# A change to a kernel

A Trainium2 kernel in raw Bass. Each change is traced through the code before it is run; then its result is given, and at the end why.

## The inputs

From the reference program:

~~~python
kernel_name = 'mk_dlrm_tower_d1_rec_r8_6a60c3'
~~~

The reference program's inputs, by name, type and shape:

~~~text
dense_ctx: float32 [512, 16]
ids: int32 [512, 39]
tbl_0: float32 [125000, 16]
tbl_1: float32 [1000, 16]
tbl_2: float32 [1000, 16]
tbl_3: float32 [1250, 16]
tbl_4: float32 [1250, 16]
tbl_5: float32 [1000, 16]
tbl_6: float32 [125000, 16]
tbl_7: float32 [125000, 16]
tbl_8: float32 [1250, 16]
tbl_9: float32 [1250, 16]
tbl_10: float32 [12500, 16]
tbl_11: float32 [1000, 16]
tbl_12: float32 [12500, 16]
tbl_13: float32 [125000, 16]
tbl_14: float32 [1250, 16]
tbl_15: float32 [1250, 16]
tbl_16: float32 [1000, 16]
tbl_17: float32 [1250, 16]
tbl_18: float32 [125000, 16]
tbl_19: float32 [1000, 16]
tbl_20: float32 [1000, 16]
tbl_21: float32 [1000, 16]
tbl_22: float32 [12500, 16]
tbl_23: float32 [1250, 16]
tbl_24: float32 [1250, 16]
tbl_25: float32 [1250, 16]
tbl_26: float32 [125000, 16]
tbl_27: float32 [1250, 16]
tbl_28: float32 [1000, 16]
tbl_29: float32 [125000, 16]
tbl_30: float32 [125000, 16]
tbl_31: float32 [12500, 16]
tbl_32: float32 [12500, 16]
tbl_33: float32 [1250, 16]
tbl_34: float32 [125000, 16]
tbl_35: float32 [1250, 16]
tbl_36: float32 [1000, 16]
tbl_37: float32 [1000, 16]
tbl_38: float32 [12500, 16]
W_top1: float32 [400, 512]
b_top1: float32 [512]
W_top2: float32 [512, 256]
b_top2: float32 [256]
W_top3: float32 [256, 1]
L0_rec_f0: float32 [1521, 128]
L0_rec_f1: float32 [4992, 128]
L0_rec_f2: float32 [4992, 128]
~~~

## The kernel

This version passes the check below.

~~~python
import numpy as np
import concourse.bass as bass
from concourse import mybir
from contextlib import ExitStack
B, F, D, M = 512, 39, 16, 128
P = 128
BLOCKS = B // P
TB = P // D
CHUNKS = 4
TILES = 4
CPOS = TILES * P
CB = TILES * TB
SH = 3
NT = 7
NSHIFT = (F + 1) // 2
FR = F + 1
PR = SH * FR
XR = SH * (NT - 1) + PR
NR = 4
STORES = -(-XR // F)
BPOS = P * D
FG = 4
NG = 10
ZF = TB * F
ZC = ZF + TB
PAD = 2 * TB
H1, H2 = 512, 256
DC = 16
def fields(g):
    return range(FG * g, min(FG * (g + 1), F))
ACT_GROUPS = [0, 2, 4, 5, 7, 9]
DVE_GROUPS = [1, 3, 6, 8]
NA, ND = len(ACT_GROUPS), len(DVE_GROUPS)
DVE_FIELDS = sum(len(fields(g)) for g in DVE_GROUPS)
POOL_GROUPS = 4
FOLDS = POOL_GROUPS
YA = 3
SUMS = 5
SLOTS = TILES * NG
Z_G = 3
ZOUT_G = 4
SUM_G = {1: 0, 3: 1, 4: 2, 6: 3, 8: 4, 9: 5}
T_SLOT = {(2, 30): 0, (2, 32): 1, (2, 35): 2, (2, 37): 3}
X0T_SLOT = 8
PROD_SLOT = {9 + 5 * t // 2: t for t in range(NT)}
L0_SLOT = {14 + 5 * t // 2: t for t in range(NT)}
X1_SLOT = 31
EARLY = 16
def slots_back(k, n, back):
    return divmod(k * SLOTS + n - back, SLOTS)
def program(nc, ids, tables, w0a, w0b, w1, w2, wt1, bt1, wt2, bt2, wt3, ctx_t, ident_d, mask_d, x0d, out):
    f32 = mybir.dt.float32
    f32r = mybir.dt.float32r
    i32 = mybir.dt.int32
    ALU = mybir.AluOpType
    ACT = mybir.ActivationFunctionType
    AX = mybir.AxisListType
    stack = ExitStack()
    with stack:
        def sb(name, shape, dt=f32):
            return stack.enter_context(nc.sbuf_tensor(name, shape, dt))
        def pb(name):
            return stack.enter_context(nc.psum_tensor(name, [P, 512], f32))
        def sem(name):
            return stack.enter_context(nc.semaphore(name))
        w1h = sb("w1h", [P, F, M], f32r)
        w1l = sb("w1l", [P, F, M], f32r)
        w2s = sb("w2s", [P, F, M])
        z_all = sb("z_all", [P, F, PAD + B])
        w1raw = z_all[:, :, :].rearrange("p f b -> p (f b)")[:, 0:F * M]
        w0braw = z_all[0:PR, :, :].rearrange("p f b -> p (f b)")[:, F * M:F * M + NT * M]
        w0s = sb("w0s", [PR, NT, M])
        x1h = sb("x1h", [P, 2, CPOS], f32r)
        x1l = sb("x1l", [P, 2, CPOS], f32r)
        xs = sb("xs", [F, P, D])
        ident = sb("ident", [P, P])
        mask = sb("mask", [P, TB])
        bdiag = sb("bdiag", [P, TILES, ZC])
        x0t = sb("x0t", [P, 2, TILES, F + 1])
        cur1 = sb("cur1", [P, TILES, M])
        acc = sb("acc", [P, 2, 2, M])
        fold = sb("fold", [P, 2, FG * M])
        out0 = sb("out0", [P, B])
        out1 = sb("out1", [P, PAD + B])
        idx = sb("idx", [P, F], i32)
        b1c = sb("b1c", [P, H1 // P])
        b2c = sb("b2c", [P, H2 // P])
        w3c = sb("w3c", [P, H2 // P])
        ctx_sb = sb("ctx_sb", [DC, B])
        yrow = sb("yrow", [1, B])
        arena = sb("arena", [P, 6256])
        prod = arena[:, 0:3072].rearrange("p (s f m) -> p s f m", s=NA, f=FG)
        rep = arena[0:PR, 3072:3584]
        z = arena[0:PR, 3584:5632].rearrange("p (s n) -> p s n", s=NR)
        emb = arena[:, 5632:5632 + F * D].rearrange("p (f d) -> p f d", d=D)
        wt1_sb = arena[:, 3072:5120].rearrange("p (k n) -> p k n", k=4)
        wt2_sb = arena[:, 2048:3072].rearrange("p (k n) -> p k n", k=4)
        h1 = arena[:, 0:2048].rearrange("p (k n) -> p k n", k=4)
        out2 = arena[:, 5632:6144]
        h2 = fold
        ya = [pb(f"ya{i}") for i in range(YA)]
        yd = [pb("yd0"), pb("yd1")]
        c0 = pb("c0")
        misc = [pb("misc0"), pb("misc1")]
        first_banks = [ya[0], yd[0], ya[1], yd[1]]
        mlp_banks = [*ya, c0]
        idx_in = sem("idx_in")
        const_in = sem("const_in")
        w1_in = sem("w1_in")
        late_in = sem("late_in")
        wt1_in = sem("wt1_in")
        wt2_in = sem("wt2_in")
        emb_in = sem("emb_in")
        out_done = sem("out_done")
        startup = sem("startup")
        w0_ready = sem("w0_ready")
        w1h_ready = sem("w1h_ready")
        w1l_ready = sem("w1l_ready")
        emb_used = sem("emb_used")
        t_start = sem("t_start")
        gather_start = sem("gather_start")
        misc_full = sem("misc_full")
        misc_free = sem("misc_free")
        xs_ready = sem("xs_ready")
        x0t_ready = sem("x0t_ready")
        x0d_done = sem("x0d_done")
        rep_in = sem("rep_in")
        roll_in = [sem(f"roll_in{i}") for i in range(NR)]
        z_ready = sem("z_ready")
        l0_done = sem("l0_done")
        x1_hi = sem("x1_hi")
        x1_ready = sem("x1_ready")
        ya_full = sem("ya_full")
        yd_full = sem("yd_full")
        prod_ready = sem("prod_ready")
        acc_step = sem("acc_step")
        fold_step = sem("fold_step")
        bdiag_ready = sem("bdiag_ready")
        sum_step = sem("sum_step")
        cur1_ready = sem("cur1_ready")
        z_in = sem("z_in")
        o2_full = sem("o2_full")
        o2_ready = sem("o2_ready")
        h1_full = sem("h1_full")
        h1_ready = sem("h1_ready")
        h2_full = sem("h2_full")
        h2_ready = sem("h2_ready")
        y_full = sem("y_full")
        y_ready = sem("y_ready")
        block = stack.enter_context(nc.Block())
        def uses(last):
            order = []
            for k in range(CHUNKS):
                for n in range(SLOTS):
                    if n % NG == Z_G:
                        order.append(("z", k, n // NG))
                    if (k, n) in T_SLOT and not last:
                        order.append(("t", T_SLOT[k, n]))
                    if n == X0T_SLOT and not (last and k == CHUNKS - 1):
                        order.append(("x0t", k))
            return {what: n for n, what in enumerate(order)}
        USES = {False: uses(False), True: uses(True)}
        assert len(USES[False]) % 2 == 0
        def misc_use(bt, last, *what):
            n = 5 + USES[last][what]
            return bt * len(USES[False]) + n, misc[n % 2]
        LAST_USE = len(USES[False]) * (BLOCKS - 1) + 5 + len(USES[True])
        def rolled(k, t):
            return (k * NT + t) % NR, (k * NT + t) // NR
        @block.sync
        def _(sp):
            sp.dma_start(idx[:], ids[0:P, :]).then_inc(idx_in, 16)
            sp.dma_start(ident[:], ident_d).then_inc(const_in, 16)
            sp.dma_start(mask[:], mask_d).then_inc(const_in, 16)
            sp.dma_start(w0s[:].rearrange("p t m -> p (t m)"), w0a).then_inc(const_in, 16)
            sp.dma_start(w0braw, w0b).then_inc(const_in, 16)
            sp.dma_start(w1raw.rearrange("p (f m) -> p f m", m=M), w1.rearrange("(f g) m -> g f m", g=M)).then_inc(w1_in, 16)
            sp.dma_start(w2s[:], w2.rearrange("(f g) m -> g f m", g=M)).then_inc(late_in, 16)
            sp.dma_start(b1c[:], bt1).then_inc(late_in, 16)
            sp.dma_start(b2c[:], bt2).then_inc(late_in, 16)
            sp.dma_start(w3c[:], wt3).then_inc(late_in, 16)
            sp.dma_start(ctx_sb[:], ctx_t).then_inc(late_in, 16)
            def store_x0(bt, first, n):
                if first == 0:
                    sp.wait_ge(xs_ready, bt * 4 + 4)
                for row in range(0, XR, F):
                    rows = min(F, XR - row)
                    sp.dma_start(x0d[row:row + rows, bass.ds(bt * BPOS + first * D, n * D)],
                                 xs[0:rows, first:first + n, :].rearrange("p b d -> p (b d)")).then_inc(x0d_done, 16)
            def load_rolled(bt, k, c, first=False):
                cols = bass.ds(bt * BPOS + k * CPOS, CPOS)
                if not first:
                    sp.wait_ge(z_ready, c * NT)
                for j in range(SH):
                    sp.dma_start(rep[j * FR:(j + 1) * FR, :], x0d[0:FR, cols]).then_inc(rep_in, 16)
                for t in range(NT):
                    slot = rolled(k, t)[0]
                    if not (first and t < NR):
                        sp.wait_ge(l0_done, c * NT + t - NR + 1)
                    sp.dma_start(z[:, slot, :], x0d[SH * t:SH * t + PR, cols]).then_inc(roll_in[slot], 16)
            def next_indices(b):
                sp.wait_ge(emb_in, b * (16 * F))
                sp.dma_start(idx[:], ids[bass.ds(b * P, P), :]).then_inc(idx_in, 16)
            store_x0(0, 0, CB)
            sp.wait_ge(x0d_done, 16 * STORES)
            load_rolled(0, 0, 0, first=True)
            store_x0(0, CB, P - CB)
            sp.wait_ge(x0d_done, 2 * 16 * STORES)
            next_indices(1)
            def block_body(bt, following):
                for k in range(CHUNKS - 1):
                    load_rolled(bt, k + 1, bt * CHUNKS + (k + 1))
                if following > 1:
                    next_indices(bt + 2)
                if following > 0:
                    store_x0(bt + 1, 0, P)
                    sp.wait_ge(x0d_done, (bt + 3) * (16 * STORES))
                    load_rolled(bt + 1, 0, bt * CHUNKS + CHUNKS)
            with sp.Fori(0, BLOCKS - 2) as bt:
                block_body(bt, 2)
            block_body(BLOCKS - 2, 1)
            block_body(BLOCKS - 1, 0)
            sp.wait_ge(x1_ready, BLOCKS * CHUNKS)
            sp.dma_start(wt1_sb[:, 0:3, :], wt1[0:3 * P, :].rearrange("(k p) n -> p k n", p=P)).then_inc(wt1_in, 16)
            sp.dma_start(wt1_sb[0:DC, 3, :], wt1[3 * P:3 * P + DC, :]).then_inc(wt1_in, 16)
            sp.wait_ge(cur1_ready, BLOCKS * 16 + 2)
            sp.dma_start(wt2_sb, wt2.rearrange("(k p) n -> p k n", p=P)).then_inc(wt2_in, 16)
            sp.wait_ge(y_ready, 1)
            sp.dma_start(out.rearrange("b o -> o b"), yrow[:]).then_inc(out_done, 16)
            sp.wait_ge(out_done, 16)
        @block.gpsimd
        def _(pool):
            def gather(f):
                nc.gpsimd.indirect_dma_start(emb[:, f, :], None, tables[f],
                                             bass.IndirectOffsetOnAxis(ap=idx[:, f:f + 1], axis=0)).then_inc(emb_in, 16)
            pool.wait_ge(idx_in, 16)
            for f in range(F):
                gather(f)
            pool.wait_ge(idx_in, 32)
            pool.wait_ge(emb_used, 1)
            for f in range(EARLY):
                gather(f)
            def tile_sum(tau, q, extra):
                s = q % 2
                total = fold[:, s, :]
                base = (tau + 1) * FOLDS
                def group(j):
                    return prod[:, j, :, :].rearrange("p f m -> p (f m)")
                extra()
                pool.wait_ge(prod_ready, tau * NA + (YA + 2))
                pool.wait_ge(cur1_ready, tau + 1)
                nc.gpsimd.tensor_tensor(total, group(0), group(1), ALU.add).then_inc(fold_step, 1)
                for j in range(2, POOL_GROUPS):
                    extra()
                    pool.wait_ge(prod_ready, tau * NA + (YA + j + 1))
                    pool.wait_ge(fold_step, base + j - 1)
                    nc.gpsimd.tensor_tensor(total, total, group(j), ALU.add).then_inc(fold_step, 1)
                extra()
                pool.wait_ge(fold_step, base + POOL_GROUPS - 1)
                nc.gpsimd.tensor_tensor(fold[:, s, 0:2 * M], fold[:, s, 0:2 * M], fold[:, s, 2 * M:4 * M],
                                        ALU.add).then_inc(fold_step, 1)
            def block_body(bt, following):
                rest = list(range(EARLY, F)) if following > 0 else []
                early = list(range(EARLY)) if following > 1 else []
                for t in range(CHUNKS * TILES):
                    if t == 12 and early:
                        pool.wait_ge(idx_in, bt * 16 + 48)
                        pool.wait_ge(emb_used, bt + 2)
                        pool.sem_inc(gather_start, 1)
                        rest = early
                    def extra():
                        if rest:
                            gather(rest.pop(0))
                    tile_sum(bt * 16 + t, t % TILES, extra)
            with pool.Fori(0, BLOCKS - 2) as bt:
                block_body(bt, 2)
            block_body(BLOCKS - 2, 1)
            block_body(BLOCKS - 1, 0)
        @block.scalar
        def _(act):
            act.sem_inc(misc_free, 2)
            act.sem_inc(prod_ready, YA)
            act.wait_ge(w1_in, 16)
            nc.scalar.activation(w1h[:].rearrange("p f m -> p (f m)"), w1raw, ACT.Copy).then_inc(w1h_ready, 1)
            def t_out(n, j, use):
                bank = use[1]
                act.wait_ge(misc_full, use[0] + 1)
                nc.scalar.activation(xs[:, :, 4 * j:4 * j + 4], bank[0:F, :].rearrange("p (d b) -> p b d", d=4), ACT.Copy)\
                    .then_inc(xs_ready, 1)
                act.wait_ge(xs_ready, n)
                act.sem_inc(misc_free, 1)
            def x0t_out(c, par, use, first=False):
                act.wait_ge(misc_full, use[0] + 1)
                if not first:
                    act.wait_ge(acc_step, c * (TILES * DVE_FIELDS) + (1 - TILES) * DVE_FIELDS)
                nc.scalar.activation(x0t[:, par, :, 0:F], use[1][:, 0:TILES * F].rearrange("p (q f) -> p q f", f=F),
                                     ACT.Copy).then_inc(x0t_ready, 1)
                act.wait_ge(x0t_ready, c + 1)
                act.sem_inc(misc_free, 1)
            def x1_hi_out(c, par):
                act.wait_ge(l0_done, c * NT + NT)
                nc.scalar.activation(x1h[:, par, :], c0[:], ACT.Copy).then_inc(x1_hi, 1)
            def z_out(col, use, cnt):
                act.wait_ge(misc_full, use[0] + 1)
                bank = use[1]
                nc.scalar.activation(z_all[:, :, bass.ds(col, TB)].rearrange("p f b -> p b f"),
                                     bank[:, 0:ZF].rearrange("p (b f) -> p b f", f=F), ACT.Copy).then_inc(z_in, 1)
                nc.scalar.activation(out1[:, bass.ds(col, TB)], bank[:, ZF:ZC], ACT.Copy).then_inc(z_in, 1)
                act.wait_ge(z_in, cnt)
                act.sem_inc(misc_free, 1)
            def products(tau, k, q, j):
                g = ACT_GROUPS[j]
                n = tau * NA + j
                bank = ya[j % YA]
                act.wait_ge(ya_full, n + 1)
                if j < POOL_GROUPS:
                    act.wait_ge(fold_step, tau * FOLDS + max(j, 1))
                else:
                    act.wait_ge(sum_step, tau * SUMS + 2 * (j - POOL_GROUPS + 1))
                for i, f in enumerate(fields(g)):
                    last = nc.scalar.activation(prod[:, j, i, :], bank[:, i * M:(i + 1) * M], ACT.Copy,
                                                scale=x0t[:, k % 2, q, f:f + 1])
                last.then_inc(prod_ready, 1)
            for j in range(4):
                t_out(j + 1, j, (j, first_banks[j]))
            x0t_out(0, 0, (4, misc[0]), first=True)
            x1_hi_out(0, 0)
            def block_body(bt, last):
                for k in range(CHUNKS):
                    ahead = not (last and k == CHUNKS - 1)
                    c = bt * CHUNKS + k
                    par = (k + 1) % 2
                    for n in range(SLOTS):
                        q, g = divmod(n, NG)
                        tau = bt * 16 + (k * TILES + q)
                        if g == ZOUT_G:
                            z_out(bt * P + (k * TILES + q) * TB, misc_use(bt, last, "z", k, q), tau * 2 + 2)
                        if not last and slots_back(k, n, 1) in T_SLOT:
                            j = T_SLOT[slots_back(k, n, 1)]
                            t_out(bt * 4 + 4 + j + 1, j, misc_use(bt, last, "t", j))
                        if ahead and n == X0T_SLOT + 1:
                            x0t_out(c + 1, par, misc_use(bt, last, "x0t", k))
                        if ahead and n == X1_SLOT:
                            x1_hi_out(c + 1, par)
                        if g in ACT_GROUPS:
                            products(tau, k, q, ACT_GROUPS.index(g))
            with act.Fori(0, BLOCKS - 1) as bt:
                block_body(bt, False)
            block_body(BLOCKS - 1, True)
            for i in range(2):
                z_out(B + i * TB, (LAST_USE + i, misc[(LAST_USE + i) % 2]), 2 * (BLOCKS * 16 + 1 + i))
            act.wait_ge(late_in, 16 * 5)
            for i in range(H1 // P):
                act.wait_ge(h1_full, i + 1)
                nc.scalar.activation(h1[:, i, :], mlp_banks[i][:], ACT.Relu, bias=b1c[:, i:i + 1])\
                    .then_inc(h1_ready, 1)
            for i in range(H2 // P):
                act.wait_ge(h2_full, i + 1)
                nc.scalar.activation(h2[:, i, :], yd[i][:], ACT.Relu, bias=b2c[:, i:i + 1]).then_inc(h2_ready, 1)
        @block.vector
        def _(dve):
            nc.vector.memset(cur1[:, 2:4, :], 0.0).then_inc(startup, 1)
            nc.vector.memset(acc[:, 1, :, :], 0.0).then_inc(startup, 1)
            nc.vector.memset(fold[:, 1, 0:2 * M], 0.0).then_inc(startup, 1)
            nc.vector.memset(bdiag[:, 2:4, :], 0.0).then_inc(startup, 1)
            nc.vector.memset(prod[:, 4:6, :, :], 0.0).then_inc(startup, 1)
            dve.wait_ge(startup, 5)
            dve.sem_inc(cur1_ready, 1)
            dve.sem_inc(fold_step, FOLDS)
            dve.sem_inc(acc_step, DVE_FIELDS)
            dve.sem_inc(bdiag_ready, 2)
            dve.wait_ge(const_in, 16 * 4)
            for q in range(TILES):
                nc.vector.tensor_copy(bdiag[:, q, ZF:ZC], mask[:]).then_inc(startup, 1)
            nc.vector.tensor_tensor(w0s[:].rearrange("p t m -> p (t m)"), w0s[:].rearrange("p t m -> p (t m)"), w0braw,
                                    ALU.add).then_inc(w0_ready, 1)
            dve.wait_ge(w1h_ready, 1)
            nc.vector.tensor_tensor(w1l[:].rearrange("p f m -> p (f m)"), w1raw,
                                    w1h[:].rearrange("p f m -> p (f m)").bitcast(f32), ALU.subtract).then_inc(w1l_ready, 1)
            def pair_products(bt, k, c, t):
                slot, loads = rolled(k, t)
                dve.wait_ge(rep_in, c * (16 * SH) + 16 * SH)
                dve.wait_ge(roll_in[slot], bt * (CHUNKS * NT // NR * 16) + (loads + 1) * 16)
                nc.vector.tensor_tensor(z[:, slot, :], z[:, slot, :], rep, ALU.mult).then_inc(z_ready, 1)
            def x1_lo_out(c, par, sample):
                dve.wait_ge(x1_hi, c + 1)
                nc.vector.tensor_tensor(x1l[:, par, :], c0[:], x1h[:, par, :].bitcast(f32), ALU.subtract)
                nc.vector.tensor_reduce(out0[:, bass.ds(sample, CB)], c0[:].rearrange("p (b d) -> p b d", d=D),
                                        AX.X, ALU.add).then_inc(x1_ready, 1)
            def add_up(tau, q, step):
                both = acc[:, q % 2, :, :].rearrange("p c m -> p (c m)")
                g4 = prod[:, 4, :, :].rearrange("p f m -> p (f m)")
                g5 = prod[:, 5, :, :].rearrange("p f m -> p (f m)")
                if step == 0:
                    dve.wait_ge(acc_step, (tau + 2) * DVE_FIELDS)
                    dve.wait_ge(prod_ready, tau * NA + (YA + 5))
                elif step == 2:
                    dve.wait_ge(prod_ready, tau * NA + (YA + 6))
                elif step == 4:
                    dve.wait_ge(fold_step, (tau + 2) * FOLDS)
                if step > 0:
                    dve.wait_ge(sum_step, (tau + 1) * SUMS + step)
                if step == 3:
                    nc.vector.tensor_tensor(both[:, 0:M], both[:, 0:M], g5[:, 2 * M:3 * M], ALU.add).then_inc(sum_step, 1)
                elif step < SUMS:
                    part = (g4[:, 0:2 * M], g4[:, 2 * M:4 * M], g5[:, 0:2 * M], None, fold[:, q % 2, 0:2 * M])[step]
                    nc.vector.tensor_tensor(both, both, part, ALU.add).then_inc(sum_step, 1)
                else:
                    nc.vector.tensor_tensor(cur1[:, q, :], both[:, 0:M], both[:, M:2 * M], ALU.add).then_inc(cur1_ready, 1)
            def make_bdiag(c, tau, k, q):
                dve.wait_ge(x0t_ready, c + 1)
                xt = x0t[:, k % 2, q, 0:F].unsqueeze(1).broadcast_to([P, TB, F])
                mk = mask[:].unsqueeze(2).broadcast_to([P, TB, F])
                nc.vector.tensor_tensor(bdiag[:, q, 0:ZF].rearrange("p (b f) -> p b f", f=F), xt, mk, ALU.mult)\
                    .then_inc(bdiag_ready, 1)
            def accumulate(tau, k, q, j):
                g = DVE_GROUPS[j]
                n = tau * ND + j
                bank = yd[j % 2]
                step = (tau + 1) * DVE_FIELDS + sum(len(fields(x)) for x in DVE_GROUPS[:j])
                dve.wait_ge(yd_full, n + 1)
                if j == 0:
                    dve.wait_ge(cur1_ready, tau + 1)
                for i, f in enumerate(fields(g)):
                    s = x0t[:, k % 2, q, f:f + 1]
                    y = bank[:, i * M:(i + 1) * M]
                    a = acc[:, q % 2, i % 2, :]
                    if j == 0 and i < 2:
                        last = nc.vector.tensor_scalar(a, y, s, None, ALU.mult)
                    else:
                        dve.wait_ge(acc_step, step + i - 1)
                        last = nc.vector.scalar_tensor_tensor(out=a, in0=y, scalar=s, in1=a, op0=ALU.mult, op1=ALU.add)
                    last.then_inc(acc_step, 1)
            for t in range(NT):
                pair_products(0, 0, 0, t)
            x1_lo_out(0, 0, 0)
            def block_body(bt, last):
                for k in range(CHUNKS):
                    ahead = not (last and k == CHUNKS - 1)
                    c = bt * CHUNKS + k
                    nk = (k + 1) % CHUNKS
                    nbt = bt + 1 if k == CHUNKS - 1 else bt
                    for n in range(SLOTS):
                        q, g = divmod(n, NG)
                        tau = bt * 16 + (k * TILES + q)
                        if g == 0:
                            dve.wait_ge(z_in, tau * 2)
                            make_bdiag(c, tau, k, q)
                        if ahead and n in PROD_SLOT:
                            pair_products(nbt, nk, c + 1, PROD_SLOT[n])
                        if ahead and n == X1_SLOT + 1:
                            x1_lo_out(c + 1, (k + 1) % 2, bt * P + (k + 1) * CB)
                        if g in DVE_GROUPS:
                            accumulate(tau, k, q, DVE_GROUPS.index(g))
                        if g in SUM_G:
                            add_up(tau - 1, (q - 1) % TILES, SUM_G[g])
            with dve.Fori(0, BLOCKS - 1) as bt:
                block_body(bt, False)
            block_body(BLOCKS - 1, True)
            for step in range(SUMS + 1):
                add_up(BLOCKS * 16 - 1, 3, step)
            dve.wait_ge(o2_full, 1)
            nc.vector.tensor_copy(out2, misc[1][:]).then_inc(o2_ready, 1)
            dve.wait_ge(y_full, 1)
            nc.vector.tensor_copy(yrow[:], misc[0][0:1, :]).then_inc(y_ready, 1)
        @block.tensor
        def _(pe):
            mm = nc.tensor.matmul
            def transpose_embeddings(j, bank):
                for i in range(4):
                    d = 4 * j + i
                    last = nc.tensor.transpose(bank[0:F, i * P:(i + 1) * P], emb[:, :, d], ident[:])
                last.then_inc(misc_full, 1)
            def x0t_mm(bt1, k, use):
                pe.wait_ge(xs_ready, bt1 * 4 + 4)
                pe.wait_ge(misc_free, use[0] + 1)
                pe.sem_inc(t_start, 1)
                xv = xs[:].rearrange("p b d -> p (b d)")
                for q in range(TILES):
                    last = nc.tensor.transpose(use[1][:, q * F:(q + 1) * F], xv[:, k * CPOS + q * P:k * CPOS + (q + 1) * P],
                                               ident[0:F, 0:F])
                last.then_inc(misc_full, 1)
            def l0_mm(c, k, t):
                if t == 0:
                    pe.wait_ge(x1_ready, c)
                pe.wait_ge(z_ready, c * NT + t + 1)
                mm(c0[:], w0s[:, t, :], z[:, rolled(k, t)[0], :], start=(t == 0), stop=(t == NT - 1)).then_inc(l0_done, 1)
            def l1_mm(tau, k, q, g):
                f0, nf = fields(g)[0], len(fields(g))
                par = k % 2
                hi = x1h[:, par, q * P:(q + 1) * P]
                lo = x1l[:, par, q * P:(q + 1) * P]
                wh = w1h[:, f0:f0 + nf, :].rearrange("p f m -> p (f m)")
                wl = w1l[:, f0:f0 + nf, :].rearrange("p f m -> p (f m)")
                if g in ACT_GROUPS:
                    j = ACT_GROUPS.index(g)
                    bank, full, n = ya[j % YA], ya_full, tau * NA + j
                    pe.wait_ge(prod_ready, n + 1)
                else:
                    j = DVE_GROUPS.index(g)
                    bank, full, n = yd[j % 2], yd_full, tau * ND + j
                    done = sum(len(fields(x)) for x in DVE_GROUPS[:j - 1]) if j else -len(fields(DVE_GROUPS[-1]))
                    pe.wait_ge(acc_step, (tau + 1) * DVE_FIELDS + done)
                o = bank[:, 0:nf * M]
                mm(o, hi, wh, start=True, stop=False)
                mm(o, hi, wl, start=False, stop=False)
                mm(o, lo, wh, start=False, stop=True).then_inc(full, 1)
            def z_mm(slot, q, use):
                pe.wait_ge(misc_free, use[0] + 1)
                pe.wait_ge(bdiag_ready, slot + 1)
                pe.wait_ge(cur1_ready, slot + 1)
                mm(use[1][:, 0:ZC], cur1[:, q, :], bdiag[:, q, :], start=True, stop=True).then_inc(misc_full, 1)
            pe.wait_ge(const_in, 16 * 4)
            pe.wait_ge(emb_in, 16 * F)
            for j in range(4):
                transpose_embeddings(j, first_banks[j])
            pe.wait_ge(misc_full, 4)
            pe.sem_inc(emb_used, 1)
            x0t_mm(0, 0, (4, misc[0]))
            pe.wait_ge(w0_ready, 1)
            for t in range(NT):
                l0_mm(0, 0, t)
            pe.wait_ge(w1h_ready, 1)
            pe.wait_ge(w1l_ready, 1)
            pe.wait_ge(startup, 9)
            def block_body(bt, last):
                for k in range(CHUNKS):
                    ahead = not (last and k == CHUNKS - 1)
                    c = bt * CHUNKS + k
                    nk = (k + 1) % CHUNKS
                    nbt = bt + 1 if k == CHUNKS - 1 else bt
                    pe.wait_ge(x1_ready, c + 1)
                    for n in range(SLOTS):
                        q, g = divmod(n, NG)
                        tau = bt * 16 + (k * TILES + q)
                        if g == Z_G:
                            z_mm(tau, (q - 2) % TILES, misc_use(bt, last, "z", k, q))
                        if not last and (k, n) in T_SLOT:
                            j = T_SLOT[k, n]
                            use = misc_use(bt, last, "t", j)
                            if j == 0:
                                pe.wait_ge(emb_in, bt * (16 * F) + 32 * F)
                                pe.wait_ge(x0d_done, (bt + 2) * (16 * STORES))
                            pe.wait_ge(misc_free, use[0] + 1)
                            pe.sem_inc(t_start, 1)
                            transpose_embeddings(j, use[1])
                            if j == 3:
                                pe.wait_ge(misc_full, use[0] + 1)
                                pe.sem_inc(emb_used, 1)
                        if ahead and n == X0T_SLOT:
                            x0t_mm(nbt, nk, misc_use(bt, last, "x0t", k))
                        if ahead and n in L0_SLOT:
                            l0_mm(c + 1, nk, L0_SLOT[n])
                        l1_mm(tau, k, q, g)
            with pe.Fori(0, BLOCKS - 1) as bt:
                block_body(bt, False)
            block_body(BLOCKS - 1, True)
            pe.wait_ge(late_in, 16 * 5)
            pe.wait_ge(wt1_in, 32)
            pe.wait_ge(prod_ready, BLOCKS * 16 * NA + YA)
            pe.wait_ge(x1_ready, BLOCKS * CHUNKS)
            for i in range(H1 // P):
                cols = slice(i * P, (i + 1) * P)
                mm(mlp_banks[i][:], wt1_sb[:, 0, cols], out0[:], start=True, stop=False)
                mm(mlp_banks[i][:], wt1_sb[0:DC, 3, cols], ctx_sb[:], start=False, stop=False)
                if i < 2:
                    z_mm(BLOCKS * 16 + i, 2 + i, (LAST_USE + i, misc[(LAST_USE + i) % 2]))
            pe.wait_ge(z_in, 2 * (BLOCKS * 16 + 2))
            for f in range(F):
                last = mm(misc[1][:], w2s[:, f, :], z_all[:, f, PAD:], start=(f == 0), stop=(f == F - 1))
            last.then_inc(o2_full, 1)
            for i in range(H1 // P):
                mm(mlp_banks[i][:], wt1_sb[:, 1, i * P:(i + 1) * P], out1[:, PAD:], start=False, stop=False)
            pe.wait_ge(o2_ready, 1)
            for i in range(H1 // P):
                mm(mlp_banks[i][:], wt1_sb[:, 2, i * P:(i + 1) * P], out2, start=False, stop=True).then_inc(h1_full, 1)
            pe.wait_ge(acc_step, (BLOCKS * 16 + 1) * DVE_FIELDS)
            pe.wait_ge(wt2_in, 16)
            for kk in range(H1 // P):
                pe.wait_ge(h1_ready, kk + 1)
                for i in range(H2 // P):
                    last = mm(yd[i][:], wt2_sb[:, kk, i * P:(i + 1) * P], h1[:, kk, :], start=(kk == 0),
                              stop=(kk == H1 // P - 1))
                    if kk == H1 // P - 1:
                        last.then_inc(h2_full, 1)
            for kk in range(H2 // P):
                pe.wait_ge(h2_ready, kk + 1)
                last = mm(misc[0][0:1, :], w3c[:, kk:kk + 1], h2[:, kk, :], start=(kk == 0), stop=(kk == H2 // P - 1))
            last.then_inc(y_full, 1)
def pair_rows():
    f = np.arange(F)
    return [(f * F + (f + s) % F, ((f + s) % F) * F + f) for s in range(NSHIFT)]
def kernel(**inputs):
    import concourse.bacc as _bacc
    from concourse.bass_utils import run_bass_kernel_spmd as _run
    a = {k: np.ascontiguousarray(v) for k, v in inputs.items()}
    w0 = a["L0_rec_f0"]
    w0a = np.zeros((PR, NT, M), w0.dtype)
    w0b = np.zeros((PR, NT, M), w0.dtype)
    for s, (ra, rb) in enumerate(pair_rows()):
        t, j = divmod(s, SH)
        w0a[j * FR:j * FR + F, t] = w0[ra]
        if s:
            w0b[j * FR:j * FR + F, t] = w0[rb]
    mask = (np.arange(P)[:, None] // D == np.arange(TB)[None, :]).astype(np.float32)
    arrays = {"ids": a["ids"]}
    for f in range(F):
        arrays[f"tbl_{f}"] = a[f"tbl_{f}"]
    arrays.update(
        w0a=w0a.reshape(PR, NT * M), w0b=w0b.reshape(PR, NT * M), w1=a["L0_rec_f1"], w2=a["L0_rec_f2"],
        wt1=a["W_top1"], bt1=np.ascontiguousarray(a["b_top1"].reshape(-1, P).T),
        wt2=a["W_top2"], bt2=np.ascontiguousarray(a["b_top2"].reshape(-1, P).T),
        wt3=np.ascontiguousarray(a["W_top3"].reshape(-1, P).T), ctx_t=np.ascontiguousarray(a["dense_ctx"].T),
        ident=np.eye(P, dtype=np.float32), mask=mask)
    nc = _bacc.Bacc("TRN2", target_bir_lowering=False, num_devices=1)
    d = {k: nc.dram_tensor(f"in_{k}", v.shape, mybir.dt.from_np(v.dtype), kind="ExternalInput").ap()
         for k, v in arrays.items()}
    out = nc.dram_tensor("out_y", (B, 1), mybir.dt.float32, kind="ExternalOutput").ap()
    x0d = nc.dram_tensor("x0_rolling", (XR, B * D), mybir.dt.float32, kind="Internal").ap()
    program(nc, d["ids"], [d[f"tbl_{f}"] for f in range(F)], d["w0a"], d["w0b"], d["w1"], d["w2"], d["wt1"], d["bt1"],
            d["wt2"], d["bt2"], d["wt3"], d["ctx_t"], d["ident"], d["mask"], x0d, out)
    r = _run(nc, [{f"in_{k}": v for k, v in arrays.items()}], core_ids=[0])
    return r.results[0]["out_y"]
~~~

## The check

Each version is built for the chip and then run in the instruction-level simulator with its race detector on. The run must end, and the outputs must be finite and agree with the reference within bounds. A version can fail by a data race, a semaphore race, a deadlock, NaN or inf, wrong values, a read of memory that it has not written, or a refusal by the build. The simulator fills memory that was never written with NaN and refuses most reads of bytes that still belong to an earlier tile. The race detector takes semaphore waits and drains, with what follows from them, as order. Queue order serves between TensorE's matmuls and transposes, except in the row-tile case below; on another engine it does not order a compute instruction's write after an earlier compute instruction's read, whatever the distance. It also counts as data races, when nothing orders them, two engines on one PSUM bank and 32-partition quadrant, reads included; two matmuls from different row tiles of one tiling mode into one bank and quadrant; and two Pool instructions in which different Q7 cores both read or both write the same 16 partitions, the cores being counted from each operand's start partition. A wait on an engine's compute instruction covers its earlier compute instructions. Most reads of SBUF or PSUM bytes last written under another tensor's name are refused, padding included.

## Change 1, to the kernel above

~~~diff
--- before.py
+++ after.py
@@ -45,6 +45,8 @@
 PROD_SLOT = {9 + 5 * t // 2: t for t in range(NT)}
 L0_SLOT = {14 + 5 * t // 2: t for t in range(NT)}
 X1_SLOT = 31
+LAST_GATHERS = 6
+WARM = (3, 2)
 EARLY = 16
 def slots_back(k, n, back):
     return divmod(k * SLOTS + n - back, SLOTS)
@@ -119,6 +121,9 @@
         emb_used = sem("emb_used")
         t_start = sem("t_start")
         gather_start = sem("gather_start")
+        last_gathers = sem("last_gathers")
+        first_full = sem("first_full")
+        first_in = [sem(f"first_in{t}") for t in range(NT)]
         misc_full = sem("misc_full")
         misc_free = sem("misc_free")
         xs_ready = sem("xs_ready")
@@ -130,6 +135,7 @@
         l0_done = sem("l0_done")
         x1_hi = sem("x1_hi")
         x1_ready = sem("x1_ready")
+        c0_read = sem("c0_read")
         ya_full = sem("ya_full")
         yd_full = sem("yd_full")
         prod_ready = sem("prod_ready")
@@ -162,11 +168,19 @@
         USES = {False: uses(False), True: uses(True)}
         assert len(USES[False]) % 2 == 0
         def misc_use(bt, last, *what):
-            n = 5 + USES[last][what]
+            n = 1 + USES[last][what]
             return bt * len(USES[False]) + n, misc[n % 2]
-        LAST_USE = len(USES[False]) * (BLOCKS - 1) + 5 + len(USES[True])
+        LAST_USE = len(USES[False]) * (BLOCKS - 1) + 1 + len(USES[True])
         def rolled(k, t):
-            return (k * NT + t) % NR, (k * NT + t) // NR
+            return (k * NT + t) % NR
+        def roll_loads(k, t):
+            first_chunk = len(range(rolled(k, t), NT, NR))
+            return (k * NT + t) // NR + 1 - first_chunk
+        first_tiles = [z[:, t, :] if t < NR else arena[0:PR, (t - NR) * CPOS:(t - NR + 1) * CPOS] for t in range(NT)]
+        def product_tile(k, t):
+            return z[:, rolled(k, t), :]
+        def transposed(bank):
+            return bank[0:F, :].rearrange("p (d b) -> p b d", d=4)
         @block.sync
         def _(sp):
             sp.dma_start(idx[:], ids[0:P, :]).then_inc(idx_in, 16)
@@ -180,41 +194,46 @@
             sp.dma_start(b2c[:], bt2).then_inc(late_in, 16)
             sp.dma_start(w3c[:], wt3).then_inc(late_in, 16)
             sp.dma_start(ctx_sb[:], ctx_t).then_inc(late_in, 16)
-            def store_x0(bt, first, n):
-                if first == 0:
-                    sp.wait_ge(xs_ready, bt * 4 + 4)
+            def store_x0(bt):
+                sp.wait_ge(xs_ready, bt * 4 + 4)
                 for row in range(0, XR, F):
                     rows = min(F, XR - row)
-                    sp.dma_start(x0d[row:row + rows, bass.ds(bt * BPOS + first * D, n * D)],
-                                 xs[0:rows, first:first + n, :].rearrange("p b d -> p (b d)")).then_inc(x0d_done, 16)
-            def load_rolled(bt, k, c, first=False):
+                    sp.dma_start(x0d[row:row + rows, bass.ds(bt * BPOS, BPOS)],
+                                 xs[0:rows].rearrange("p b d -> p (b d)")).then_inc(x0d_done, 16)
+            def load_rolled(bt, k, c):
                 cols = bass.ds(bt * BPOS + k * CPOS, CPOS)
-                if not first:
-                    sp.wait_ge(z_ready, c * NT)
+                sp.wait_ge(z_ready, c * NT)
                 for j in range(SH):
                     sp.dma_start(rep[j * FR:(j + 1) * FR, :], x0d[0:FR, cols]).then_inc(rep_in, 16)
                 for t in range(NT):
-                    slot = rolled(k, t)[0]
-                    if not (first and t < NR):
-                        sp.wait_ge(l0_done, c * NT + t - NR + 1)
+                    slot = rolled(k, t)
+                    sp.wait_ge(l0_done, c * NT + t - NR + 1)
                     sp.dma_start(z[:, slot, :], x0d[SH * t:SH * t + PR, cols]).then_inc(roll_in[slot], 16)
             def next_indices(b):
                 sp.wait_ge(emb_in, b * (16 * F))
                 sp.dma_start(idx[:], ids[bass.ds(b * P, P), :]).then_inc(idx_in, 16)
-            store_x0(0, 0, CB)
+            next_indices(1)
+            sp.wait_ge(startup, 7)
+            sp.wait_ge(xs_ready, 4)
+            first_chunk = xs[:, 0:CB, :].rearrange("p b d -> p (b d)")
+            for j in range(SH):
+                sp.dma_start(rep[j * FR:j * FR + F, :], first_chunk).then_inc(first_in[0], 16)
+            for s in range(NSHIFT):
+                t, j = divmod(s, SH)
+                tile = first_tiles[t]
+                sp.dma_start(tile[j * FR:j * FR + F - s, :], first_chunk[s:F]).then_inc(first_in[t], 16)
+                if s:
+                    sp.dma_start(tile[j * FR + F - s:j * FR + F, :], first_chunk[0:s]).then_inc(first_in[t], 16)
+            store_x0(0)
             sp.wait_ge(x0d_done, 16 * STORES)
-            load_rolled(0, 0, 0, first=True)
-            store_x0(0, CB, P - CB)
-            sp.wait_ge(x0d_done, 2 * 16 * STORES)
-            next_indices(1)
             def block_body(bt, following):
                 for k in range(CHUNKS - 1):
                     load_rolled(bt, k + 1, bt * CHUNKS + (k + 1))
                 if following > 1:
                     next_indices(bt + 2)
                 if following > 0:
-                    store_x0(bt + 1, 0, P)
-                    sp.wait_ge(x0d_done, (bt + 3) * (16 * STORES))
+                    store_x0(bt + 1)
+                    sp.wait_ge(x0d_done, (bt + 2) * (16 * STORES))
                     load_rolled(bt + 1, 0, bt * CHUNKS + CHUNKS)
             with sp.Fori(0, BLOCKS - 2) as bt:
                 block_body(bt, 2)
@@ -235,6 +254,8 @@
                                              bass.IndirectOffsetOnAxis(ap=idx[:, f:f + 1], axis=0)).then_inc(emb_in, 16)
             pool.wait_ge(idx_in, 16)
             for f in range(F):
+                if f == F - LAST_GATHERS:
+                    pool.sem_inc(last_gathers, 1)
                 gather(f)
             pool.wait_ge(idx_in, 32)
             pool.wait_ge(emb_used, 1)
@@ -283,10 +304,8 @@
             act.wait_ge(w1_in, 16)
             nc.scalar.activation(w1h[:].rearrange("p f m -> p (f m)"), w1raw, ACT.Copy).then_inc(w1h_ready, 1)
             def t_out(n, j, use):
-                bank = use[1]
                 act.wait_ge(misc_full, use[0] + 1)
-                nc.scalar.activation(xs[:, :, 4 * j:4 * j + 4], bank[0:F, :].rearrange("p (d b) -> p b d", d=4), ACT.Copy)\
-                    .then_inc(xs_ready, 1)
+                nc.scalar.activation(xs[:, :, 4 * j:4 * j + 4], transposed(use[1]), ACT.Copy).then_inc(xs_ready, 1)
                 act.wait_ge(xs_ready, n)
                 act.sem_inc(misc_free, 1)
             def x0t_out(c, par, use, first=False):
@@ -321,9 +340,10 @@
                     last = nc.scalar.activation(prod[:, j, i, :], bank[:, i * M:(i + 1) * M], ACT.Copy,
                                                 scale=x0t[:, k % 2, q, f:f + 1])
                 last.then_inc(prod_ready, 1)
-            for j in range(4):
-                t_out(j + 1, j, (j, first_banks[j]))
-            x0t_out(0, 0, (4, misc[0]), first=True)
+            for j in range(0, 4, 2):
+                act.wait_ge(first_full, j + 1)
+                nc.scalar.activation(xs[:, :, 4 * j:4 * j + 4], transposed(first_banks[j]), ACT.Copy).then_inc(xs_ready, 1)
+            x0t_out(0, 0, (0, misc[0]), first=True)
             x1_hi_out(0, 0)
             def block_body(bt, last):
                 for k in range(CHUNKS):
@@ -363,8 +383,10 @@
             nc.vector.memset(acc[:, 1, :, :], 0.0).then_inc(startup, 1)
             nc.vector.memset(fold[:, 1, 0:2 * M], 0.0).then_inc(startup, 1)
             nc.vector.memset(bdiag[:, 2:4, :], 0.0).then_inc(startup, 1)
-            nc.vector.memset(prod[:, 4:6, :, :], 0.0).then_inc(startup, 1)
-            dve.wait_ge(startup, 5)
+            nc.vector.memset(prod[:, :, :, :], 0.0).then_inc(startup, 1)
+            nc.vector.memset(rep, 0.0).then_inc(startup, 1)
+            nc.vector.memset(z, 0.0).then_inc(startup, 1)
+            dve.wait_ge(startup, 7)
             dve.sem_inc(cur1_ready, 1)
             dve.sem_inc(fold_step, FOLDS)
             dve.sem_inc(acc_step, DVE_FIELDS)
@@ -378,15 +400,14 @@
             nc.vector.tensor_tensor(w1l[:].rearrange("p f m -> p (f m)"), w1raw,
                                     w1h[:].rearrange("p f m -> p (f m)").bitcast(f32), ALU.subtract).then_inc(w1l_ready, 1)
             def pair_products(bt, k, c, t):
-                slot, loads = rolled(k, t)
-                dve.wait_ge(rep_in, c * (16 * SH) + 16 * SH)
-                dve.wait_ge(roll_in[slot], bt * (CHUNKS * NT // NR * 16) + (loads + 1) * 16)
-                nc.vector.tensor_tensor(z[:, slot, :], z[:, slot, :], rep, ALU.mult).then_inc(z_ready, 1)
+                dve.wait_ge(rep_in, c * (16 * SH))
+                dve.wait_ge(roll_in[rolled(k, t)], bt * (CHUNKS * NT // NR * 16) + 16 * roll_loads(k, t))
+                nc.vector.tensor_tensor(product_tile(k, t), product_tile(k, t), rep, ALU.mult).then_inc(z_ready, 1)
             def x1_lo_out(c, par, sample):
                 dve.wait_ge(x1_hi, c + 1)
-                nc.vector.tensor_tensor(x1l[:, par, :], c0[:], x1h[:, par, :].bitcast(f32), ALU.subtract)
+                nc.vector.tensor_tensor(x1l[:, par, :], c0[:], x1h[:, par, :].bitcast(f32), ALU.subtract).then_inc(x1_ready, 1)
                 nc.vector.tensor_reduce(out0[:, bass.ds(sample, CB)], c0[:].rearrange("p (b d) -> p b d", d=D),
-                                        AX.X, ALU.add).then_inc(x1_ready, 1)
+                                        AX.X, ALU.add).then_inc(c0_read, 1)
             def add_up(tau, q, step):
                 both = acc[:, q % 2, :, :].rearrange("p c m -> p (c m)")
                 g4 = prod[:, 4, :, :].rearrange("p f m -> p (f m)")
@@ -431,8 +452,13 @@
                         dve.wait_ge(acc_step, step + i - 1)
                         last = nc.vector.scalar_tensor_tensor(out=a, in0=y, scalar=s, in1=a, op0=ALU.mult, op1=ALU.add)
                     last.then_inc(acc_step, 1)
+            for j in range(1, 4, 2):
+                dve.wait_ge(first_full, j + 1)
+                nc.vector.tensor_copy(xs[:, :, 4 * j:4 * j + 4], transposed(first_banks[j])).then_inc(xs_ready, 1)
             for t in range(NT):
-                pair_products(0, 0, 0, t)
+                loads = (SH if t == 0 else 0) + sum(2 if s else 1 for s in range(SH * t, min(SH * (t + 1), NSHIFT)))
+                dve.wait_ge(first_in[t], 16 * loads)
+                nc.vector.tensor_tensor(first_tiles[t], first_tiles[t], rep, ALU.mult).then_inc(z_ready, 1)
             x1_lo_out(0, 0, 0)
             def block_body(bt, last):
                 for k in range(CHUNKS):
@@ -466,11 +492,11 @@
         @block.tensor
         def _(pe):
             mm = nc.tensor.matmul
-            def transpose_embeddings(j, bank):
+            def transpose_embeddings(j, bank, full):
                 for i in range(4):
                     d = 4 * j + i
                     last = nc.tensor.transpose(bank[0:F, i * P:(i + 1) * P], emb[:, :, d], ident[:])
-                last.then_inc(misc_full, 1)
+                last.then_inc(full, 1)
             def x0t_mm(bt1, k, use):
                 pe.wait_ge(xs_ready, bt1 * 4 + 4)
                 pe.wait_ge(misc_free, use[0] + 1)
@@ -480,11 +506,11 @@
                     last = nc.tensor.transpose(use[1][:, q * F:(q + 1) * F], xv[:, k * CPOS + q * P:k * CPOS + (q + 1) * P],
                                                ident[0:F, 0:F])
                 last.then_inc(misc_full, 1)
-            def l0_mm(c, k, t):
+            def l0_mm(c, t, tile):
                 if t == 0:
-                    pe.wait_ge(x1_ready, c)
+                    pe.wait_ge(c0_read, c)
                 pe.wait_ge(z_ready, c * NT + t + 1)
-                mm(c0[:], w0s[:, t, :], z[:, rolled(k, t)[0], :], start=(t == 0), stop=(t == NT - 1)).then_inc(l0_done, 1)
+                mm(c0[:], w0s[:, t, :], tile, start=(t == 0), stop=(t == NT - 1)).then_inc(l0_done, 1)
             def l1_mm(tau, k, q, g):
                 f0, nf = fields(g)[0], len(fields(g))
                 par = k % 2
@@ -510,19 +536,25 @@
                 pe.wait_ge(bdiag_ready, slot + 1)
                 pe.wait_ge(cur1_ready, slot + 1)
                 mm(use[1][:, 0:ZC], cur1[:, q, :], bdiag[:, q, :], start=True, stop=True).then_inc(misc_full, 1)
+            def warm_up(n):
+                for _ in range(n):
+                    mm(c0[:], ident[0:PR, :], w0s[:, 0:4, :].rearrange("p t m -> p (t m)"), start=True, stop=True)
             pe.wait_ge(const_in, 16 * 4)
+            pe.wait_ge(w0_ready, 1)
+            pe.wait_ge(last_gathers, 1)
+            warm_up(WARM[0])
             pe.wait_ge(emb_in, 16 * F)
             for j in range(4):
-                transpose_embeddings(j, first_banks[j])
-            pe.wait_ge(misc_full, 4)
+                transpose_embeddings(j, first_banks[j], first_full)
+            pe.wait_ge(first_full, 4)
             pe.sem_inc(emb_used, 1)
-            x0t_mm(0, 0, (4, misc[0]))
-            pe.wait_ge(w0_ready, 1)
+            x0t_mm(0, 0, (0, misc[0]))
+            warm_up(WARM[1])
             for t in range(NT):
-                l0_mm(0, 0, t)
+                l0_mm(0, t, first_tiles[t])
             pe.wait_ge(w1h_ready, 1)
             pe.wait_ge(w1l_ready, 1)
-            pe.wait_ge(startup, 9)
+            pe.wait_ge(startup, 11)
             def block_body(bt, last):
                 for k in range(CHUNKS):
                     ahead = not (last and k == CHUNKS - 1)
@@ -540,17 +572,17 @@
                             use = misc_use(bt, last, "t", j)
                             if j == 0:
                                 pe.wait_ge(emb_in, bt * (16 * F) + 32 * F)
-                                pe.wait_ge(x0d_done, (bt + 2) * (16 * STORES))
+                                pe.wait_ge(x0d_done, (bt + 1) * (16 * STORES))
                             pe.wait_ge(misc_free, use[0] + 1)
                             pe.sem_inc(t_start, 1)
-                            transpose_embeddings(j, use[1])
+                            transpose_embeddings(j, use[1], misc_full)
                             if j == 3:
                                 pe.wait_ge(misc_full, use[0] + 1)
                                 pe.sem_inc(emb_used, 1)
                         if ahead and n == X0T_SLOT:
                             x0t_mm(nbt, nk, misc_use(bt, last, "x0t", k))
                         if ahead and n in L0_SLOT:
-                            l0_mm(c + 1, nk, L0_SLOT[n])
+                            l0_mm(c + 1, L0_SLOT[n], product_tile(nk, L0_SLOT[n]))
                         l1_mm(tau, k, q, g)
             with pe.Fori(0, BLOCKS - 1) as bt:
                 block_body(bt, False)
@@ -558,7 +590,7 @@
             pe.wait_ge(late_in, 16 * 5)
             pe.wait_ge(wt1_in, 32)
             pe.wait_ge(prod_ready, BLOCKS * 16 * NA + YA)
-            pe.wait_ge(x1_ready, BLOCKS * CHUNKS)
+            pe.wait_ge(c0_read, BLOCKS * CHUNKS)
             for i in range(H1 // P):
                 cols = slice(i * P, (i + 1) * P)
                 mm(mlp_banks[i][:], wt1_sb[:, 0, cols], out0[:], start=True, stop=False)
~~~

### Trace

1. Hunks in order.
- Constants LAST_GATHERS=6 and WARM=(3,2) are added.
- Semaphores last_gathers, first_full, first_in[0..6] and c0_read are added.
- The misc use base goes from 5 to 1. `rolled` now returns only the slot, and `roll_loads` is new.
- `first_tiles` uses z slots 0..3 and arena columns 0:1536.
- SP: `store_x0` covers a whole block. The first chunk is copied SBUF to SBUF from xs, and `next_indices(1)` moves earlier.
- Pool signals before gather 33.
- ACT copies first banks 0 and 2, DVE copies 1 and 3.
- DVE gains wider memsets and new first-chunk products. x1_ready moves to the subtract, and c0_read goes on the reduce.
- PE gains warm-up matmuls into c0 and new wait values.

2. Misc numbering. The first x0t is use 0 on misc[0] and waits for misc_free 1; ACT supplies 2 at the start. The loop's first use is 1+0=1 on misc[1] and waits for misc_free 2. Use 2 needs 3, which comes only from `x0t_out(0, ...)` freeing misc[0]. misc_full reaches 1 from x0t, and ACT waits for 0+1. The base fell by 4, so parity at LAST_USE is unchanged. The four transposes now count on first_full, and both sides moved consistently.

3. First banks. PE increments first_full once per bank. ACT waits for 1 and 3 (ya[0], ya[1]); DVE waits for 2 and 4 (yd[0], yd[1]). No bank is shared by the two readers. Could l1_mm overwrite a bank while it is being read, given that prod_ready was pre-incremented by 3? PE passes `pe.wait_ge(xs_ready, bt1 * 4 + 4)` in x0t_mm first, and that 4 needs all four copies complete.

4. xs_ready now has two incrementing engines. Can 4 be met by a different mix? Increment 5 is t_out in block 0, k=2. It comes behind PE's misc_full, and PE had already waited for xs_ready 4. So 4 always means exactly these four. The writes cover d in 0:4, 4:8, 8:12 and 12:16, which are interleaved but disjoint bytes. ACT's later `wait_ge(xs_ready, n)` begins at 5. The DVE copy is [39,128,4] fp32 from PSUM to SBUF, which is legal.

5. Memory of first_tiles. PR=120 and CPOS=512. Tiles 4, 5 and 6 lie on arena 0:512, 512:1024 and 1024:1536, which are prod groups 0, 1 and 2. Groups 4 and 5 (2048:3072) are read by add_up(-1), and they are untouched. ACT's first product write to group 0 follows `act.wait_ge(l0_done, c * NT + NT)` = 7, so PE's reads of the tiles are finished. Pool reads the groups only after prod_ready shows ACT's writes.

6. Initialization. DVE issues seven memsets, each incrementing startup, and SP waits for 7 before its DMAs. The four mask copies are issued only after DVE's own wait for 7, so they cannot help meet it. PE's 11 is 7+4. The z memset ends at 5632, where emb begins, so the gathers are not touched.

7. Layout of the first chunk. `first_chunk` is [39, 32*16=512]. For s=3t+j, rows 40j..40j+38-s get xs[s:39] and the next s rows get xs[0:s]. The ordinary load gives x0d row (3t+40j+i), which is field (3t+j+i) mod 39, the same field. Row 39 of each group is zero from the memset, and its w0s row is zero. For t=6, j=2 no DMA writes rows 80:120; they stay zero, with zero weights. Nothing unwritten is read.

8. first_in counts. t=0: 3 rep loads, 1 for s=0 and 2+2 for s=1,2, so 8; DVE computes 3+5=8. t=1..5: 6 each. t=6: s=18,19 give 4. Every wait is for the full total. rep is covered by the t=0 wait on the same engine.

9. Rolled loads. First-chunk counts by slot are 2,2,2,1. For k=1, t=0: slot 3, 7//4+1-1=1 load, wait 16. For k=1, t=1: slot 0, 8//4+1-2=1, wait 16. For k=1, t=4: slot 3, 11//4+1-1=2, wait 32. For k=3, t=6: slot 27%4=3, 27//4+1-1=6. For block 1, k=0, t=0: 112+16*(1-2)=96, the sixth load of slot 0 after five in block 0. That agrees. rep_in for c=1 waits for 48, after exactly three loads.

10. Overwriting the z slots. Chunk 1, t=0 writes slot 3 after l0_done 4, which is the matmul on first_tiles[3]. t=1 writes slot 0 after 5, and its reader was matmul 0. t=4 writes slot 3 again after 8, so the previous load has been consumed. rep is replaced after z_ready 7, after all seven first products.

11. x0d. XR=138 and STORES=4. The initial wait is 64. Inside the block, (bt+2)*64 follows store bt+1. PE waits for (bt+1)*64 before the transposes that lead to overwriting xs, so block bt's stores have read it. The first-chunk DMAs also read xs; DVE's first_in waits, then z_ready and PE's l0 waits, finish them before that overwrite.

12. idx. `next_indices(1)` waits for emb_in 624, so the first gathers have finished with idx. Pool's next gathers need idx_in 32 and emb_used 1. PE grants emb_used after first_full 4, so emb is free and emb_in 624 was unambiguous.

13. Splitting x1_ready. The subtract needs x1_hi, so x1_ready c+1 covers both x1h and x1l for l1_mm. The unsignalled use was c0: the reduce may still be reading it. l0_mm at t=0 now has `pe.wait_ge(c0_read, c)`, and the MLP waits for c0_read 16 before reading out0 and writing c0. SP loads wt1 over rep and z after x1_ready 16, which implies l0_done 112 and all products; that load does not touch out0 or c0.

14. Warm-up. Operands are ident[0:120,:] and w0s[:,0:4,:] as [120,512], fp32, one bank. const_in 64 and w0_ready precede them, so both operands are written. Nobody reads c0 until l0_done 7, and the l0 matmul at t=0 starts fresh on the same engine with the same 120 rows. TensorE queue order serves between them.

15. Circular waits at startup. PE needs w0_ready, which DVE gives before it waits for w1h_ready. ACT gives w1h_ready before first_full. Pool raises last_gathers without waiting on PE. SP's emb_in wait comes after all constant DMAs are issued. DVE copies banks 1 and 3 before waiting for first_in, so SP's xs_ready 4 can arrive. No cycle forms.

16. Weighing. No fault was found. The riskiest new access is the placing of tiles 4..6 over prod, closed by ACT's l0_done wait for 7; next is c0 after the moved signal, closed by c0_read. The remaining doubt is whether the detector handles the interleaved xs writes by ACT and DVE byte-exactly. The forecast is a pass.

Verdict before the run: it passes the check (chance of passing: 88 in 100).

### Result

The version passed the check.

## Why change 1 passed

A near version failed with a semaphore race:

~~~text
SemaphoreRace: PE (I-6905) waits for semaphore $106 emb_in >= 528, which can be met by Pool (I-557) (incremented it to 16), Pool (I-560) (incremented it to 32), Pool (I-563) (incremented it to 48), Pool (I-566) (incremented it to 64), Pool (I-569) (incremented it to 80), Pool (I-572) (incremented it to 96), Pool (I-575) (incremented it to 112), Pool (I-578) (incremented it to 128), Pool (I-581) (incremented it to 144), Pool (I-584) (incremented it to 160), Pool (I-587) (incremented it to 176), Pool (I-590) (incremented it to 192), Pool (I-593) (incremented it to 208), Pool (I-596) (incremented it to 224), Pool (I-599) (incremented it to 240), Pool (I-602) (incremented it to 256), Pool (I-605 [cut]
~~~

From that version to this one:

~~~diff
--- before.py
+++ after.py
@@ -46,4 +46,5 @@
 L0_SLOT = {14 + 5 * t // 2: t for t in range(NT)}
 X1_SLOT = 31
+LAST_GATHERS = 6
 WARM = (3, 2)
 EARLY = 16
@@ -121,4 +122,5 @@
         t_start = sem("t_start")
         gather_start = sem("gather_start")
+        last_gathers = sem("last_gathers")
         first_full = sem("first_full")
         first_in = [sem(f"first_in{t}") for t in range(NT)]
@@ -253,4 +255,6 @@
             pool.wait_ge(idx_in, 16)
             for f in range(F):
+                if f == F - LAST_GATHERS:
+                    pool.sem_inc(last_gathers, 1)
                 gather(f)
             pool.wait_ge(idx_in, 32)
@@ -538,5 +542,5 @@
             pe.wait_ge(const_in, 16 * 4)
             pe.wait_ge(w0_ready, 1)
-            pe.wait_ge(emb_in, 16 * (F - 6))
+            pe.wait_ge(last_gathers, 1)
             warm_up(WARM[0])
             pe.wait_ge(emb_in, 16 * F)
~~~

The rule, from the check's text and the message, is that no different increments may be able to meet a wait; an increment that the wait did not count is safe when it is ordered after the wait or after the increments that the wait counted.

The near version waited with `pe.wait_ge(emb_in, 16 * (F - 6))`, which is 16 × 33 = 528 out of 39 × 16 = 624. All 39 gathers increment `emb_in`, and nothing orders their completions. Any 33 of them could reach 528, including some of the last six. The message names this wait on PE and lists many Pool increments that can meet it. The Trainium skill's DMA page agrees: DMAs do not complete in queue order, and an intermediate value does not tell which data has landed.

The passing version waits on `last_gathers`. Its only increment is `pool.sem_inc(last_gathers, 1)`, issued once at f = 33. It marks that 33 gathers were issued, not that they landed. That suffices because `warm_up` reads only `ident` and `w0s`, guarded by `const_in` and `w0_ready`.

The embeddings are read only after `pe.wait_ge(emb_in, 16 * F)`. That full count needs every first gather, and Pool starts the next ones only after `pool.wait_ge(emb_used, 1)`, which PE grants after the transposes.

The trace in hindsight. The forecast was right. Step 12 decides the gather side: 39 × 16 = 624 is a full total, and `emb_used` holds back the next gathers. Step 14 shows that the warm-up needs no gathered data. Step 15 looks at `last_gathers` only for a circular wait; it does not note that the semaphore has a single increment. Recounted: 8, 6 and 4 first-chunk DMAs, `startup` 11, loads 1, 2 and 6, and `l0_done` 4, 5 and 8. The doubt in step 16 about the interleaved `xs` writes is settled for the simulator only; a chip was not run.

To carry over. When a wait is added to start work partway through a batch of DMAs that share a semaphore, check whether its value is the full total or every increment that it does not count is ordered after the wait or after the increments that it counts; if only issue progress matters, check that the separate signal's increments are ordered in the same way, as a single one is, and that no data read relies on it.
